# A change to a kernel

A Trainium2 kernel in raw Bass. Each change is traced through the code before it is run; then its result is given, and at the end why.

## The inputs

The reference program's inputs, by name, type and shape:

~~~text
x: float32 [16, 56, 512]
ctx_4096: float32 [16, 1500, 512]
L0_xattn_Wq: float32 [512, 512]
L0_xattn_bq: float32 [512]
L0_xattn_Wk: float32 [512, 512]
L0_xattn_bk: float32 [512]
L0_ffn_gate_w: float32 [16, 512]
L0_ffn_bias: float32 [16]
L0_ffn_Wg: float32 [16, 256, 512]
L0_ffn_Wu: float32 [16, 256, 512]
L0_ffn_Wd: float32 [16, 512, 256]
L0_ffn_Sg: float32 [256, 512]
L0_ffn_Su: float32 [256, 512]
L0_ffn_Sd: float32 [512, 256]
~~~

## The kernel

This version passes the check below. Parts that the changes do not touch are left out, as marked.

~~~python
import concourse.bass as bass
from concourse import mybir
from contextlib import ExitStack
import numpy as np
BATCH, TEXT, DIM = 16, 56, 512
CTX = 1500
EXPERTS, INNER, TOPK = 16, 256, 4
P = 128
KD = DIM // P
KI = INNER // P
PAIRS = BATCH // 2
HALF = P // 2
PAIR_TOKENS = 2 * TEXT
TOKENS = BATCH * TEXT
ROW_TILE = 125
ROW_TILES = CTX // ROW_TILE
SHIFT = P - ROW_TILE
GROUPS = 3
PER_GROUP = ROW_TILES // GROUPS
CHUNKS = 3
CHUNK = CTX // CHUNKS
SCALE = float(DIM) ** -0.5
EPS = 1e-5
REGION = 1024
TILES_MAX = -(-TOKENS // P)
DUMP = EXPERTS * REGION
WFREE = KD * 2 * INNER + KI * DIM
UP = KD * 2 * INNER
ROW = DIM + EXPERTS
SETS = 3
THIRDS = 3
THIRD = WFREE // THIRDS
LISTS = EXPERTS * TILES_MAX
TILES = 48
TABLES = 8
SHARED = TOKENS // P
T_TURNS, T_COL, T_EXPERT, T_PIECES, T_TURN, T_FIRST, T_LOAD, T_HALF = (i * TILES for i in range(TABLES))
C_ID, C_TRI, C_IOTA, C_REGION = 0, P, 2 * P, 2 * P + EXPERTS
C_VALID = C_REGION + EXPERTS
C_DUMP = C_VALID + 1
C_STEP = C_DUMP + TOPK
C_TOK = C_STEP + 1
C_THR = C_TOK + 1
C_ALL = C_THR + TILES_MAX
class Chain:
    def __init__(self, eng, sem):
        self.eng, self.sem, self.base, self.n = eng, sem, 0, 0
    def mark(self, ins):
        ins.then_inc(self.sem, 1)
        self.n += 1
    def link(self, ins):
        self.mark(ins)
        self.eng.wait_ge(self.sem, self.base + self.n)
    def body(self, start, i, per):
        self.base, self.n = start + i * per, 0
    def now(self):
        return self.base + self.n
def moe_attention_kernel(nc, x, ctx, ctx_t, wq, bq, wk, bk, gate_t, gate_b, experts, shared,
# ... lines 59 to 62 left out
    ALU, ACT, AX = mybir.AluOpType, mybir.ActivationFunctionType, mybir.AxisListType
    h_rows = nc.dram_tensor("h_rows", [TOKENS + P, ROW], fp32, kind="Internal").ap()
# ... lines 65 to 68 left out
    with es:
        def sb(name, shape, dt=fp32):
            return es.enter_context(nc.sbuf_tensor(name, shape, dt))
        def sem(name):
            return es.enter_context(nc.semaphore(name))
        def before(name, shape, later):
            with nc.sbuf_tensor(name, shape, fp32) as first:
                pass
            left = int(np.prod(shape[1:]))
            seconds = []
            for part, n, dt in later:
                seconds.append(sb(part, [P, n], dt))
                left -= n
            assert left >= 0
            if left:
                sb(f"{name}_rest", [P, left])
            return first, seconds
        with nc.sbuf_tensor("ctx_rows", [P, GROUPS, 2, PER_GROUP * DIM], fp32) as ctx_rows:
            with nc.sbuf_tensor("ctx_cols", [P, KD * 2 * CTX], fp32) as ctx_cols:
                with nc.sbuf_tensor("w_qk", [P, 2 * KD * DIM], fp32) as w_qk:
                    pass
                with nc.sbuf_tensor("w_qk_rest", [P, 2 * KD * DIM - WFREE], fp32):
                    with nc.sbuf_tensor("shared_hi", [P, WFREE], f32r) as shared_hi:
                        pass
        w_hi = sb("w_hi", [P, SETS * WFREE], f32r)
        w_lo = sb("w_lo", [P, SETS * WFREE], f32r)
        w_raw = sb("w_raw", [P, SETS * WFREE])
        sb("w_rest", [P, GROUPS * 2 * PER_GROUP * DIM + 2 * KD * CTX + 2 * KD * DIM - 3 * SETS * WFREE])
        xs = sb("xs", [P, PAIRS, DIM])
        w_fold = sb("w_fold", [P, KD, DIM])
        fold_cols = sb("fold_cols", [P, KD + 1])
        c_row = sb("c_row", [P, DIM])
        with nc.sbuf_tensor("shared_raw", [P, WFREE], fp32) as shared_raw:
# ... lines 102 to 174 left out
        behind = sb("behind", [P, 1])
        upto = sb("upto", [P, 1])
        dump_row = sb("dump_row", [P, 1])
        above = sb("above", [P, EXPERTS, TILES_MAX])
        n_tiles = sb("n_tiles", [P, EXPERTS])
        active = sb("active", [P, EXPERTS])
        tiles_upto = sb("tiles_upto", [P, EXPERTS])
        tiles_below = sb("tiles_below", [P, EXPERTS])
        turns_upto = sb("turns_upto", [P, EXPERTS])
        turns_below = sb("turns_below", [P, EXPERTS])
        over = sb("over", [P, EXPERTS])
        over_n = sb("over_n", [P, EXPERTS])
        over_on = sb("over_on", [P, EXPERTS])
        begun = sb("begun", [P, EXPERTS])
        begun_n = sb("begun_n", [P, EXPERTS])
        is_turn = sb("is_turn", [P, EXPERTS])
        is_turn_e = sb("is_turn_e", [P, EXPERTS])
        first_t = sb("first_t", [P, 1])
        end_t = sb("end_t", [P, 1])
        expert_t = sb("expert_t", [P, 1])
        col_t = sb("col_t", [P, 1])
        turn_t = sb("turn_t", [P, 1])
        size_t = sb("size_t", [P, 1])
        done_t = sb("done_t", [P, 1])
        share_t = sb("share_t", [P, THIRDS])
        ready_t = sb("ready_t", [P, THIRDS])
        thirds_t = sb("thirds_t", [P, 1])
        all_thirds = sb("all_thirds", [P, 1])
        all_turns = sb("all_turns", [P, 1])
        last_turn = sb("last_turn", [P, 1])
        is_first = sb("is_first", [P, 1])
        odd_t = sb("odd_t", [P, 1])
        halves = sb("halves", [P, TILES // 2])
        half_at = sb("half_at", [P, TILES // 2])
        none16 = sb("none16", [P, EXPERTS])
        tables = sb("tables", [P, TABLES])
        plan = sb("plan", [1, TABLES * TILES], i32)
        take_at = [sb(f"take_at{i}", [P, 1], i32) for i in range(2)]
        add_at = [sb(f"add_at{i}", [P, 1], i32) for i in range(2)]
        taken = [sb(f"taken{i}", [P, ROW]) for i in range(2)]
        taken_w = sb("taken_w", [P, 2])
        taken_hi = sb("taken_hi", [P, KD, P], f32r)
        taken_lo = sb("taken_lo", [P, KD, P], f32r)
        ident = cst[:, C_ID:C_ID + P]
        iota16 = cst[:, C_IOTA:C_IOTA + EXPERTS]
        valid = cst[:, C_VALID:C_VALID + 1]
        scores = es.enter_context(nc.psum_tensor("scores", [P, CHUNKS, 512], fp32))
        b3, b4, b5, b6, b7 = (es.enter_context(nc.psum_tensor(n, [P, 512], fp32))
# ... lines 223 to 244 left out
        raw_loaded, raw_ready, hi_ready, lo_ready = (sem(n) for n in ("raw_loaded", "raw_ready", "hi_ready", "lo_ready"))
        gathered, added, shared_taken = ([sem(f"{n}{i}") for i in range(2)] for n in ("gathered", "added", "shared_taken"))
        take_named, add_named = sem("take_named"), sem("add_named")
        tt_ready, taken_hi_ready, taken_lo_ready, w_ready = (sem(n) for n in ("tt_ready", "taken_hi_ready",
                                                                              "taken_lo_ready", "w_ready"))
        gu_ready, half_ready, gated_ready, z_rows_ready = (sem(n) for n in ("gu_ready", "half_ready", "gated_ready",
                                                                           "z_rows_ready"))
        zt_ready, zt_hi_ready, zt_lo_ready = sem("zt_ready"), sem("zt_hi_ready"), sem("zt_lo_ready")
        yt_ready, ysb_ready = sem("yt_ready"), sem("ysb_ready")
        folded_half = sem("folded_half")
        waited = sem("waited")
        dve_step, pool_step = sem("dve_step"), sem("pool_step")
        block = es.enter_context(nc.Block())
        def settle(eng):
            eng.sem_inc(waited, 1)
        def pair_of(turn):
            return (turn + PAIRS - 1) % PAIRS
        def load_x(eng, turn):
            for b in range(2):
                at = pair_of(turn) if isinstance(turn, int) else turn - 1
                done = x0_loaded if isinstance(turn, int) and turn == 0 else x_loaded
                eng.dma_start(xs[HALF * b:HALF * b + TEXT, bass.ds(turn, 1), :], x_v[b][:, bass.ds(at, 1), :]
                              ).then_inc(done, 16)
        def skip_of(turn):
            return SHIFT if isinstance(turn, int) and turn == 0 else 0
        def rows_in(turn):
            return ROW_TILE + skip_of(turn)
# ... lines 272 to 276 left out
        def entry(eng, table, at, most):
            return eng.value_load(plan[0:1, bass.ds(at + table, 1)], min_val=0, max_val=most)
        def inner_pairs(eng):
            return eng.value_load(plan[0:1, T_HALF:T_HALF + 1], min_val=TOKENS * TOPK // P // 2 - 2, max_val=TILES // 2 - 2)
# ... lines 281 to 283 left out
        def _(sp):
# ... lines 285 to 289 left out
            def load_cols(r, k):
                sp.dma_start(ctx_cols[:, k * 2 * CTX:(k + 1) * 2 * CTX],
                             ctx_t[bass.ds(r, 1), k, :, :].rearrange("a p n -> (a p) n")).then_inc(cols_loaded[k], 16)
            def load_rows(r, g, skip=0):
                for b in range(2):
                    rows = ctx_flat[bass.ds(r * (2 * CTX) + (b * CTX - skip * ROW_TILES), P * ROW_TILES), :]
                    sp.dma_start(ctx_rows[:, g, b, :],
                                 rows.rearrange("(p g c) d -> g p (c d)", g=GROUPS, c=PER_GROUP)[g]
                                 ).then_inc(rows_loaded[g], 16)
# ... lines 299 to 306 left out
            def reload_cols(r):
                for k in range(KD):
                    sp.wait_ge(cols_used, r * KD + (k + 1))
                    load_cols(r, k)
            def reload_rows(r):
                for g in range(GROUPS):
                    sp.wait_ge(rows_used, r * GROUPS + (g + 1))
                    load_rows(r, g)
# ... lines 315 to 319 left out
            def load_raw(k):
                e = entry(sp, T_LOAD, k, EXPERTS - 1)
                at = k % SETS * WFREE if isinstance(k, int) else sp.snap(k % SETS * WFREE, min_val=0,
                                                                        max_val=(SETS - 1) * WFREE)
                sp.dma_start(w_raw[:, bass.ds(at, WFREE)],
                             experts[bass.ds(e, 1), :, :].rearrange("a p n -> (a p) n")).then_inc(raw_loaded, 16)
                sp.wait_ge(raw_loaded, (k + 1) * 16)
                sp.sem_inc(raw_ready, THIRDS)
            for t in range(SHARED):
                if t == 0:
                    sp.wait_ge(h_stored, (PAIRS - 1) * 32 + 16)
                if t > 1:
                    sp.wait_ge(tt_ready, t - 1)
                if t == SHARED - 1:
                    sp.wait_ge(h_stored, PAIRS * 32 + 16)
# ... lines 335 to 341 left out
            n_turns = sp.value_load(plan[0:1, T_TURNS:T_TURNS + 1], min_val=TOPK, max_val=EXPERTS)
            with sp.Fori(SETS, n_turns) as k:
                sp.wait_ge(lo_ready, (k - (SETS - 1)) * THIRDS)
                settle(sp)
                load_raw(k)
        @block.gpsimd
        def _(pool):
            nc.gpsimd.memset(neg_half[:], -0.5).then_inc(pool_step, 1)
            nc.gpsimd.memset(zero_rows[:], 0.0).then_inc(init_ready, 1)
            pool.wait_ge(pool_step, 1)
            pool.wait_ge(init_ready, 1)
            for i in range(2):
                pool.dma_start(out[TOKENS + i * HALF:TOKENS + (i + 1) * HALF, :], zero_rows[0:HALF, 0:DIM]
                               ).then_inc(added[i], 16)
            def power(i):
                pool.wait_ge(var_ready, i + 1)
                nc.gpsimd.tensor_tensor(rstd[:], var_eps[:], neg_half[:], ALU.pow).then_inc(rstd_ready, 1)
            power(0)
            power(1)
            with pool.Fori(1, PAIRS - 1) as p:
                power(p * 2)
                power(p * 2 + 1)
            power(2 * PAIRS - 2)
            def add_shared(t):
                pool.wait_ge(ysb_ready, t + 1)
                nc.gpsimd.indirect_dma_start(
                    out[:, :], bass.IndirectOffsetOnAxis(ap=shared_at[:, t:t + 1], axis=0),
                    y_sb[:, t % 2 * DIM:(t % 2 + 1) * DIM], None, compute_op=ALU.add).then_inc(added[t % 2], 16)
            def gather(t, i):
                pool.wait_ge(take_named, t - (SHARED - 1))
                settle(pool)
                nc.gpsimd.indirect_dma_start(
                    taken[i][:, :], None, h_rows[:, :], bass.IndirectOffsetOnAxis(ap=take_at[i][:, 0:1], axis=0)
                    ).then_inc(gathered[i], 16)
            def add(t, i):
                first = entry(pool, T_FIRST, t - SHARED, TILES + SHARED)
                pool.wait_ge(added[0], pool.snap((first + 1) // 2 * 16 + 16, min_val=16, max_val=16 * TILES))
                settle(pool)
                pool.wait_ge(added[1], pool.snap(first // 2 * 16 + 16, min_val=16, max_val=16 * TILES))
                settle(pool)
                pool.wait_ge(add_named, t - (SHARED - 2))
                settle(pool)
                pool.wait_ge(ysb_ready, t + 1)
                settle(pool)
                nc.gpsimd.indirect_dma_start(
                    out[:, :], bass.IndirectOffsetOnAxis(ap=add_at[i][:, 0:1], axis=0), y_sb[:, i * DIM:(i + 1) * DIM],
                    None, compute_op=ALU.add).then_inc(added[i], 16)
            pool.wait_ge(shared_named, 1)
            power(2 * PAIRS - 1)
            pool.wait_ge(acc_stored, 2 * 32)
            add_shared(0)
            add_shared(1)
            add_shared(2)
            add_shared(3)
            pool.wait_ge(init_stored, 16)
            pool.wait_ge(h_stored, PAIRS * 32 + 16)
            pool.wait_ge(plan_ready, 1)
            n_inner = inner_pairs(pool)
            gather(SHARED, 1)
            gather(SHARED + 1, 0)
# ... lines 402 to 406 left out
            add_shared(6)
            with pool.Fori(0, n_inner - 1) as pair:
                for k in range(2):
                    t = pair * 2 + (SHARED + k)
# ... lines 411 to 416 left out
            for i in range(2):
                pool.wait_ge(added[i], n_inner * 16 + 48 + (SHARED + 1 - i) // 2 * 16)
        @block.tensor
        def _(pe):
            def transposes(bank, src):
                for k in range(KD):
                    last = nc.tensor.transpose(bank[:, k * P:(k + 1) * P], src[:, k * P:(k + 1) * P], ident)
                return last
            def x_transpose(p, bank):
                pe.wait_ge(xn_ready, p + 1)
                transposes(bank, xn).then_inc(xt_ready, 1)
# ... lines 428 to 444 left out
            def fold_c():
                for k in range(KD):
                    last = nc.tensor.matmul(b3[:, :], bk_sb[:, k:k + 1].to_broadcast([P, P]), wq_sb[:, k, :],
                                            start=(k == 0), stop=(k == KD - 1))
                last.then_inc(fold_ready, 1)
            def project(p):
                pe.wait_ge(xnt_ready, p + 1)
                for m in range(KD):
                    for k in range(KD):
                        last = nc.tensor.matmul(b7[:, m * P:(m + 1) * P], w_fold[:, k, m * P:(m + 1) * P],
                                                xn_t[:, k, :], start=(k == 0), stop=(k == KD - 1))
                last.then_inc(g_ready, 1)
# ... lines 457 to 469 left out
            def transpose_probs(p, g):
                bank = (b4, b5)[g % 2]
                if g == 0:
                    pe.wait_ge(probs_ready, p + 1)
                if g == 2:
                    pe.wait_ge(ptt_ready, p * GROUPS + 1)
                for c in range(PER_GROUP):
                    at, n = (g * PER_GROUP + c) * P + SHIFT - skip_of(p), rows_in(p)
                    last = nc.tensor.transpose(bank[0:n, c * P:(c + 1) * P], probs[:, at:at + n], ident)
                last.then_inc(pt_ready, 1)
            def attend(p, g):
                pe.wait_ge(ptt_ready, p * GROUPS + (g + 1))
                pe.wait_ge(rows_loaded[g], (p + 1) * 32)
                for c in range(PER_GROUP):
                    for b in range(2):
                        at = (g * PER_GROUP + c) * P + HALF * b
                        first, end = g + c == 0, g * PER_GROUP + c == ROW_TILES - 1
                        last = nc.tensor.matmul(b3[HALF * b:HALF * (b + 1), :],
                                                probs_t[0:rows_in(p), at:at + HALF],
                                                ctx_rows[0:rows_in(p), g, b, c * DIM:(c + 1) * DIM],
                                                start=first, stop=end)
                last.then_inc(rows_used, 1)
            def h_transpose(r, bank):
                pe.wait_ge(h_ready, r + 1)
                transposes(bank, h).then_inc(ht_ready, 1)
            def gate(r, bank):
                pe.wait_ge(htt_ready, r + 1)
                for k in range(KD):
                    last = nc.tensor.matmul(bank[:, 0:EXPERTS], h_t_now[:, k, :], gate_sb[:, k, :],
                                            start=(k == 0), stop=(k == KD - 1))
                last.then_inc(gate_ready, 1)
            def ranks(r):
                pe.wait_ge(mask_ready, r + 1)
                nc.tensor.matmul(scores[:, 0, 0:EXPERTS], tri[:], mask[:], start=True, stop=True)
                nc.tensor.matmul(scores[:, 0, EXPERTS:2 * EXPERTS], ones[:], mask[:], start=True, stop=True
                                 ).then_inc(rank_ready, 1)
            def fill_lists(r):
                pe.wait_ge(spread_ready, r + 1)
                for e in range(EXPERTS):
                    at = 2 * EXPERTS + e * 2 * TILES_MAX
                    last = nc.tensor.matmul(scores[:, 0, at:at + 2 * TILES_MAX], spread[:, e, :],
                                            named[:, e, :, :].rearrange("p j c -> p (j c)"), start=True, stop=True)
                last.then_inc(lists_ready, 1)
            def lay_tables():
                pe.wait_ge(tables_ready, 1)
                for i in range(TABLES):
                    last = nc.tensor.matmul(scores[0:1, 2, i * TILES:(i + 1) * TILES], tables[:, i:i + 1],
                                            ident[:, 0:TILES], start=True, stop=True)
                last.then_inc(table_rows_ready, 1)
# ... lines 519 to 570 left out
            def taken_transpose(t, i):
                pe.wait_ge(gathered[i], (t - SHARED) // 2 * 16 + 16)
                settle(pe)
                transposes(b4, taken[i]).then_inc(tt_ready, 1)
            def shared_transpose(t):
                pe.wait_ge(shared_taken[t % 2], t // 2 * 16 + 16)
                transposes(b4, taken[t % 2]).then_inc(tt_ready, 1)
            def part(bank, a, w, at, k, n, start=False, stop=False):
                return nc.tensor.matmul(bank, a[:, k, :], w[:, bass.ds(at + k * n, n)], start=start, stop=stop)
            def up_hi(t, i, hi, lo, at):
                pe.wait_ge(taken_hi_ready, t + 1)
                settle(pe)
                for k in range(KD):
                    part(tile_banks[i][:, :], taken_hi, hi, at, k, 2 * INNER, start=(k == 0))
                    part(tile_banks[i][:, :], taken_hi, lo, at, k, 2 * INNER)
            def up_lo(t, i, hi, at):
                pe.wait_ge(taken_lo_ready, t + 1)
                settle(pe)
                for k in range(KD):
                    last = part(tile_banks[i][:, :], taken_lo, hi, at, k, 2 * INNER, stop=(k == KD - 1))
                last.then_inc(gu_ready, 1)
            def z_transpose(t):
                pe.wait_ge(z_rows_ready, t + 1)
                settle(pe)
                for i in range(KI):
                    last = nc.tensor.transpose(b5[:, i * P:(i + 1) * P], z_rows[:, i * P:(i + 1) * P], ident)
                last.then_inc(zt_ready, 1)
# ... lines 598 to 611 left out
            def turn_of(t):
                turn = entry(pe, T_TURN, t - SHARED, EXPERTS - 1)
                return turn, pe.snap(turn % SETS * WFREE, min_val=0, max_val=(SETS - 1) * WFREE)
            def split_turn(turn):
                pe.wait_ge(lo_ready, turn * THIRDS + THIRDS)
                settle(pe)
            pe.wait_ge(ptt_ready, PAIRS * GROUPS)
            shared_transpose(0)
            attend(last_pair, 2)
            pe.wait_ge(rank_read, last_pair)
            pe.wait_ge(shared_lo_ready, THIRDS)
            up_hi(0, 0, shared_hi, shared_lo, 0)
            up_lo(0, 0, shared_hi, 0)
# ... lines 625 to 677 left out
            def held(register):
                return pe.snap(register, min_val=0, max_val=(SETS - 1) * WFREE)
# ... lines 680 to 698 left out
        def _(act):
            def copy_x_t(p, bank):
                act.wait_ge(xt_ready, p + 1)
                nc.scalar.copy(xn_t[:].rearrange("p k n -> p (k n)"), bank[:, :]).then_inc(xnt_ready, 1)
            def softmax(p):
                act.wait_ge(bias_ready, p + 1)
                nc.scalar.activation(probs_of_rows, scores[:, :, 0:CHUNK].rearrange("p n (c q) -> p n c q", q=ROW_TILE),
                                     ACT.Exp, bias=exp_bias[:], scale=SCALE, accum_out=row_sum[:]
                                     ).then_inc(probs_ready, 1)
            def copy_probs_t(p):
                for g in range(GROUPS):
                    act.wait_ge(pt_ready, p * GROUPS + (g + 1))
                    nc.scalar.copy(probs_t[0:rows_in(p), g * PER_GROUP * P:(g + 1) * PER_GROUP * P],
                                   (b4, b5)[g % 2][0:rows_in(p), :]).then_inc(ptt_ready, 1)
            def copy_h_t(r, bank):
                act.wait_ge(ht_ready, r + 2)
                nc.scalar.copy(h_t_now[:].rearrange("p k n -> p (k n)"), bank[:, :]).then_inc(htt_ready, 1)
            def store_h(r):
                act.wait_ge(weights_ready, r + 1)
                settle(act)
                for b in range(2):
                    at = r * PAIR_TOKENS + b * TEXT
                    if not isinstance(r, int):
                        at = act.snap(at, min_val=0, max_val=TOKENS - TEXT)
                    act.dma_start(h_rows[bass.ds(at, TEXT), :],
                                  h[HALF * b:HALF * b + TEXT, :]).then_inc(h_stored, 16)
            def gate_exp(r, bank):
                act.wait_ge(gate_ready, r + 1)
                nc.scalar.activation(g_exp[:], bank[:, 0:EXPERTS], ACT.Exp, scale=-1.0).then_inc(gexp_ready, 1)
            def store_acc(first, n):
                act.wait_ge(x1_ready, first + n)
                at = pair_of(first)
                for b in range(2):
                    act.dma_start(out_v[b][:, at:at + n, :], xs[HALF * b:HALF * b + TEXT, first:first + n, :]
                                  ).then_inc(acc_stored, 16)
# ... lines 734 to 767 left out
            def third_hi(at):
                nc.scalar.copy(w_hi[:, bass.ds(at, THIRD)], w_raw[:, bass.ds(at, THIRD)]).then_inc(hi_ready, 1)
            def thirds_hi(n):
                act.wait_ge(raw_ready, n + 1)
                settle(act)
                third_hi(act.snap(n % (SETS * THIRDS) * THIRD, min_val=0, max_val=(SETS * THIRDS - 1) * THIRD))
            def taken_to_hi(t):
                act.wait_ge(tt_ready, t + 1)
                settle(act)
                nc.scalar.copy(taken_hi[:].rearrange("p k n -> p (k n)"), b4[:, :]).then_inc(taken_hi_ready, 1)
            def half(t, i):
                act.wait_ge(gu_ready, t + 1)
                settle(act)
                nc.scalar.activation(half_tanh[:], tile_banks[i][:, 0:INNER], ACT.Tanh, scale=0.5).then_inc(half_ready, 1)
            def z_to_hi(t):
                act.wait_ge(zt_ready, t + 1)
                settle(act)
                nc.scalar.copy(zt_hi_cols[:], b5[:, 0:INNER]).then_inc(zt_hi_ready, 1)
            def keep_y(t, i):
                act.wait_ge(yt_ready, t + 1)
                settle(act)
                act.wait_ge(added[i], t // 2 * 16 + 16)
                settle(act)
                nc.scalar.copy(y_sb[:, i * DIM:(i + 1) * DIM], y_banks[i]).then_inc(ysb_ready, 1)
            def name_add(t, i):
                col = entry(act, T_COL, t - SHARED, LISTS + EXPERTS - 1)
                nc.scalar.copy(add_at[i][:], list_to[:, bass.ds(col, 1)]).then_inc(add_named, 1)
            done = act.alloc_register("act_thirds")
            act.reg_mov(done, THIRDS)
            def more_thirds(t):
                upto = entry(act, T_PIECES, t - SHARED, THIRDS * EXPERTS)
                with act.If_lt(done, upto):
                    act.wait_ge(yt_ready, t - 1)
                    settle(act)
                    with act.Fori(act.snap(done, min_val=0, max_val=THIRDS * EXPERTS), upto) as n:
                        thirds_hi(n)
                    act.reg_mov(done, upto)
# ... lines 805 to 831 left out
            act.wait_ge(rows_used, GROUPS * PAIRS)
            act.wait_ge(raw_ready, THIRDS)
            third_hi(0)
            z_to_hi(5)
# ... lines 836 to 842 left out
            def step(t, i):
                z_to_hi(t - 1)
                half(t, i)
                taken_to_hi(t + 1)
                keep_y(t - 2, i)
                if not isinstance(t, int):
                    name_add(t - 2, i)
                more_thirds(t + 1)
# ... lines 851 to 867 left out
        def _(dve):
            ch = Chain(dve, dve_step)
            def normalise(i, src, dst, done):
                settle(dve)
                ch.link(nc.vector.bn_stats(stats[:], src))
                settle(dve)
                ch.link(nc.vector.bn_aggr(mean_var[:], stats[:]))
                nc.vector.tensor_scalar_add(var_eps[:], mean_var[:, 1:2], EPS).then_inc(var_ready, 1)
                dve.wait_ge(rstd_ready, i + 1)
                nc.vector.tensor_scalar(dst, src, mean_var[:, 0:1], rstd[:], ALU.subtract, ALU.mult
                                        ).then_inc(done, 1)
            def pair_x(p):
                return xs[:, bass.ds(p, 1), :].rearrange("p a n -> p (a n)")
            def norm_x(p, i):
                if isinstance(p, int) and p == 0:
                    dve.wait_ge(pad_loaded, 32)
                    dve.wait_ge(x0_loaded, 32)
                else:
                    dve.wait_ge(x_loaded, p * 32)
                    dve.wait_ge(xt_ready, p)
                normalise(i, pair_x(p), xn[:, :], xn_ready)
            def finish_attention(r, i):
                dve.wait_ge(probs_ready, r + 1)
                ch.link(nc.vector.reciprocal(row_inv[:], row_sum[:]))
                dve.wait_ge(rows_used, (r + 1) * GROUPS)
                nc.vector.scalar_tensor_tensor(pair_x(r), b3[:, :], row_inv[:], pair_x(r), ALU.mult, ALU.add
                                               ).then_inc(x1_ready, 1)
                dve.wait_ge(x1_ready, r + 1)
                dve.wait_ge(h_stored, r * 32 + 16)
                dve.wait_ge(ht_ready, r + 1)
                normalise(i, pair_x(r), h[:, 0:DIM], h_ready)
            def score_max(p):
                dve.wait_ge(cols_used, (p + 1) * KD)
                ch.link(nc.vector.reduce_max(row_max[:], scores[:, :, 0:CHUNK], axis=AX.XY))
                ch.link(nc.vector.tensor_scalar(max_c[:], row_max[:], c_sb[:], -SCALE, ALU.add, ALU.mult))
                nc.vector.scalar_tensor_tensor(exp_bias[:], c_sb[:], SCALE, max_c[:], ALU.mult, ALU.add
                                               ).then_inc(bias_ready, 1)
            def add_g_bias(p):
                dve.wait_ge(g_ready, p + 1)
                nc.vector.tensor_tensor(g_t[:], b7[:, :].rearrange("p (k n) -> p k n", k=KD),
                                        fold_cols[:, 0:KD].unsqueeze(2).to_broadcast([P, KD, P]), ALU.add
                                        ).then_inc(gt_ready, 1)
            def row_bias(p):
                dve.wait_ge(xn_ready, p + 1)
                ch.link(nc.vector.scalar_tensor_tensor(c_products[:], xn[:], 1.0,
                                                       c_row[:], ALU.mult, ALU.mult, accum_out=c_sum[:]))
                ch.link(nc.vector.tensor_tensor(c_sb[:], c_sum[:], fold_cols[:, KD:], ALU.add))
            def pick(r):
# ... lines 916 to 927 left out
                ch.link(nc.vector.reduce_sum(picked[:], onehot[:].rearrange("p k e -> p e k"), axis=AX.X))
                nc.vector.tensor_scalar(mask[:], picked[:], valid, None, ALU.mult).then_inc(mask_ready, 1)
            def weigh(r):
                ch.link(nc.vector.reduce_sum(w_sum[:], top[:, 0:TOPK], axis=AX.X))
                ch.link(nc.vector.tensor_scalar_add(w_inv[:], w_sum[:], 1e-20))
                ch.link(nc.vector.reciprocal(w_sum[:], w_inv[:]))
                ch.link(nc.vector.tensor_scalar(w_half[:], top[:, 0:TOPK], w_sum[:], 0.5, ALU.mult, ALU.mult))
                ch.link(nc.vector.tensor_tensor(weighted[:], onehot[:],
                                                w_half[:].unsqueeze(2).to_broadcast([P, TOPK, EXPERTS]), ALU.mult))
                nc.vector.reduce_sum(h[:, DIM:ROW], weighted[:].rearrange("p k e -> p e k"), axis=AX.X
                                     ).then_inc(weights_ready, 1)
# ... lines 939 to 951 left out
            def enter(r):
                for c in range(2):
                    ch.mark(nc.vector.tensor_scalar(named[:, :, :, c], in_tile[:],
                                                    token_parts[:, bass.ds(r, 1), c:c + 1].rearrange("p a c -> p (a c)"),
                                                    None, ALU.mult))
                nc.vector.tensor_tensor(spread[:], place_b[:].unsqueeze(2).to_broadcast([P, EXPERTS, P]),
                                        iota_b[:].unsqueeze(1).to_broadcast([P, EXPERTS, P]), ALU.is_equal
                                        ).then_inc(spread_ready, 1)
            def take_lists(r):
                dve.wait_ge(lists_ready, r + 1)
                ch.mark(nc.vector.tensor_tensor(lists[:].rearrange("p l c -> p (l c)"), lists[:].rearrange("p l c -> p (l c)"),
                                                scores[:, 0, 2 * EXPERTS:2 * EXPERTS + 2 * LISTS], ALU.add))
                dve.wait_ge(dve_step, ch.now())
                dve.sem_inc(rank_read, 1)
# ... lines 966 to 970 left out
            ch.mark(nc.vector.scalar_tensor_tensor(
                iota128[:].rearrange("p (a b) -> p a b", b=EXPERTS),
                iota16[:, 0:P // EXPERTS].unsqueeze(2).to_broadcast([P, P // EXPERTS, EXPERTS]), float(EXPERTS),
                iota16.unsqueeze(1).to_broadcast([P, P // EXPERTS, EXPERTS]), ALU.mult, ALU.add))
            nc.vector.memset(none16[:], 0.0)
            ch.mark(nc.vector.reduce_sum(behind[:], cst[:, C_TRI:C_TRI + P], axis=AX.X))
            for i in range(PAIRS):
                ch.link(nc.vector.tensor_scalar_add(token[:, i:i + 1], cst[:, C_TOK:C_TOK + 1],
                                                    float(i * PAIR_TOKENS)))
            ch.link(nc.vector.tensor_scalar(half_at[:], iota128[:, 0:TILES // 2], 2.0, 4.0, ALU.mult, ALU.add))
            ch.mark(nc.vector.tensor_scalar_add(iota_b[:], iota128[:], 1.0))
            ch.mark(nc.vector.tensor_scalar(upto[:], behind[:], -1.0, float(P - 1), ALU.mult, ALU.add))
            ch.link(nc.vector.tensor_scalar_add(dump_row[:], behind[:], float(TOKENS + P)))
            ch.link(nc.vector.tensor_scalar(early[:], upto[:], float(PAIR_TOKENS), float(TOKENS), ALU.is_lt, ALU.mult))
            ch.link(nc.vector.tensor_scalar(shared_place[:], cst[:, C_THR:C_ALL], upto[:], -float(PAIR_TOKENS), ALU.add,
                                            ALU.add))
            ch.link(nc.vector.tensor_tensor(shared_place[:, 0:1], shared_place[:, 0:1], early[:], ALU.add))
            nc.vector.tensor_copy(shared_at[:], shared_place[:]).then_inc(shared_named, 1)
            for rows in (list_at, list_to):
                ch.mark(nc.vector.tensor_scalar(rows[:, LISTS:], dump_row[:].to_broadcast([P, EXPERTS]), -float(P), None,
                                                ALU.add))
            wide = [P, PAIRS, TILES_MAX]
            ch.link(nc.vector.tensor_tensor(token_over[:], token[:].unsqueeze(2).to_broadcast(wide),
                                            cst[:, C_THR:C_ALL].unsqueeze(1).to_broadcast(wide), ALU.is_ge))
            ch.link(nc.vector.reduce_sum(token_parts[:, :, 0], token_over[:], axis=AX.X))
            ch.link(nc.vector.scalar_tensor_tensor(token_parts[:, :, 1], token_parts[:, :, 0], -float(P), token[:],
                                                   ALU.mult, ALU.add))
            ch.mark(nc.vector.tensor_scalar_add(token_parts[:, :, 1], token_parts[:, :, 1], float(P)))
            ch.link(nc.vector.memset(probs_slots[:, :, :, 0:SHIFT], 0.0))
            norm_x(0, 0)
# ... lines 1001 to 1016 left out
            def body(p):
                finish_attention(p - 1, p * 2)
                if not isinstance(p, int):
                    norm_x(p + 1, p * 2 + 1)
                score_max(p)
                pick(p - 1)
                weigh(p - 1)
                if not isinstance(p, int):
                    add_g_bias(p + 1)
                    row_bias(p + 1)
            dve.wait_ge(shared_loaded, 16)
            for n in range(THIRDS):
                dve.wait_ge(shared_hi_ready, n + 1)
                nc.vector.tensor_tensor(shared_lo[:, n * THIRD:(n + 1) * THIRD], shared_raw[:, n * THIRD:(n + 1) * THIRD],
                                        shared_hi[:, n * THIRD:(n + 1) * THIRD], ALU.subtract
                                        ).then_inc(shared_lo_ready, 1)
            start, per = ch.now(), 32
# ... lines 1034 to 1040 left out
            def list_rows():
                ch.link(nc.vector.tensor_scalar(empty[:], lists[:, :, 0], 0.5, None, ALU.is_lt))
                ch.mark(nc.vector.tensor_scalar(fill[:], empty[:], dump_row[:], -float(P), ALU.mult, ALU.add))
                ch.link(nc.vector.scalar_tensor_tensor(raw_at[:], lists[:, :, 0], float(P), lists[:, :, 1], ALU.mult, ALU.add))
                ch.mark(nc.vector.tensor_tensor(list_at[:, 0:LISTS], raw_at[:], fill[:], ALU.add))
                ch.link(nc.vector.tensor_tensor(place_at[:], raw_at[:], fill[:], ALU.add))
                ch.link(nc.vector.tensor_scalar(wrapped[:], place_at[:], float(PAIR_TOKENS), float(TOKENS), ALU.is_lt, ALU.mult))
                ch.link(nc.vector.scalar_tensor_tensor(wrapped[:], empty[:], float(PAIR_TOKENS), wrapped[:], ALU.mult, ALU.add))
                ch.mark(nc.vector.scalar_tensor_tensor(list_to[:, 0:LISTS], place_at[:], -float(PAIR_TOKENS), wrapped[:], ALU.add,
                                                       ALU.add))
                dve.wait_ge(dve_step, ch.now())
                dve.sem_inc(list_named, 1)
            def count_tiles():
                wide = [P, EXPERTS, TILES_MAX]
                ch.link(nc.vector.tensor_tensor(above[:], base[:].unsqueeze(2).to_broadcast(wide),
                                                cst[:, C_THR:C_ALL].unsqueeze(1).to_broadcast(wide), ALU.is_gt))
                ch.link(nc.vector.reduce_sum(n_tiles[:], above[:], axis=AX.X))
                ch.mark(nc.vector.tensor_scalar_min(active[:], n_tiles[:], 1.0))
                ch.link(nc.vector.tensor_tensor_scan(tiles_upto[:], none16[:], n_tiles[:], 0.0, ALU.add, ALU.add))
                ch.mark(nc.vector.tensor_tensor(tiles_below[:], tiles_upto[:], n_tiles[:], ALU.subtract))
                ch.link(nc.vector.tensor_tensor_scan(turns_upto[:], none16[:], active[:], 0.0, ALU.add, ALU.add))
                ch.link(nc.vector.tensor_tensor(turns_below[:], turns_upto[:], active[:], ALU.subtract))
            def find_turns():
                ch.mark(nc.vector.tensor_scalar(over[:], tiles_upto[:], upto[:], None, ALU.is_le))
                ch.mark(nc.vector.tensor_scalar(begun[:], tiles_below[:], upto[:], None, ALU.is_le))
                ch.link(nc.vector.tensor_scalar(is_turn[:], turns_below[:], upto[:], None, ALU.is_equal))
                ch.mark(nc.vector.reduce_sum(expert_t[:], over[:], axis=AX.X))
                ch.mark(nc.vector.tensor_tensor(over_n[:], over[:], n_tiles[:], ALU.mult))
                ch.mark(nc.vector.tensor_tensor(over_on[:], over[:], active[:], ALU.mult))
                ch.mark(nc.vector.tensor_tensor(begun_n[:], begun[:], n_tiles[:], ALU.mult))
                ch.link(nc.vector.tensor_tensor(is_turn_e[:], is_turn[:], active[:], ALU.mult))
                ch.mark(nc.vector.reduce_sum(first_t[:], over_n[:], axis=AX.X))
                ch.mark(nc.vector.reduce_sum(turn_t[:], over_on[:], axis=AX.X))
                ch.mark(nc.vector.reduce_sum(end_t[:], begun_n[:], axis=AX.X))
                ch.mark(nc.vector.reduce_sum(all_turns[:], active[:], axis=AX.X))
            def fill_tables():
                ch.link(nc.vector.tensor_tensor(is_turn_e[:], is_turn_e[:], iota16, ALU.mult))
                ch.mark(nc.vector.scalar_tensor_tensor(col_t[:], expert_t[:], float(TILES_MAX), upto[:], ALU.mult, ALU.add))
                ch.mark(nc.vector.tensor_tensor(size_t[:], end_t[:], first_t[:], ALU.subtract))
                ch.mark(nc.vector.tensor_tensor(done_t[:], upto[:], first_t[:], ALU.subtract))
                ch.mark(nc.vector.tensor_scalar_add(last_turn[:], all_turns[:], -1.0))
                ch.mark(nc.vector.tensor_scalar(all_thirds[:], all_turns[:], float(THIRDS), None, ALU.mult))
                ch.mark(nc.vector.tensor_tensor(is_first[:], first_t[:], upto[:], ALU.is_equal))
                ch.link(nc.vector.tensor_scalar(halves[:], half_at[:], tiles_upto[:, EXPERTS - 1:EXPERTS], None, ALU.is_lt))
                ch.mark(nc.vector.tensor_scalar(share_t[:], iota16[:, 1:1 + THIRDS], size_t[:], 1.0 / THIRDS, ALU.mult, ALU.mult))
                ch.mark(nc.vector.tensor_scalar_add(done_t[:], done_t[:], 1.25))
                ch.mark(nc.vector.tensor_tensor(tables[:, 1:2], col_t[:], first_t[:], ALU.subtract))
                ch.mark(nc.vector.tensor_scalar_min(tables[:, 2:3], expert_t[:], float(EXPERTS - 1)))
                ch.mark(nc.vector.tensor_tensor(tables[:, 4:5], turn_t[:], last_turn[:], ALU.min))
                ch.mark(nc.vector.scalar_tensor_tensor(tables[:, 5:6], first_t[:], float(SHARED), is_first[:], ALU.add, ALU.mult))
                ch.mark(nc.vector.reduce_sum(tables[:, 6:7], is_turn_e[:], axis=AX.X))
                ch.mark(nc.vector.reduce_sum(tables[:, 7:8], halves[:], axis=AX.X))
                ch.link(nc.vector.tensor_copy(tables[:, 0:1], all_turns[:]))
                ch.link(nc.vector.tensor_scalar(ready_t[:], share_t[:], done_t[:], None, ALU.is_le))
                ch.link(nc.vector.reduce_sum(thirds_t[:], ready_t[:], axis=AX.X))
                ch.link(nc.vector.scalar_tensor_tensor(thirds_t[:], turn_t[:], float(THIRDS), thirds_t[:], ALU.mult, ALU.add))
                ch.link(nc.vector.tensor_scalar_add(thirds_t[:], thirds_t[:], float(THIRDS)))
                ch.mark(nc.vector.tensor_tensor(tables[:, 3:4], thirds_t[:], all_thirds[:], ALU.min))
                dve.wait_ge(dve_step, ch.now())
                dve.sem_inc(tables_ready, 1)
            def third_lo(at):
                nc.vector.tensor_tensor(w_lo[:, bass.ds(at, THIRD)], w_raw[:, bass.ds(at, THIRD)],
                                        w_hi[:, bass.ds(at, THIRD)], ALU.subtract).then_inc(lo_ready, 1)
            done = dve.alloc_register("dve_thirds")
            dve.reg_mov(done, THIRDS)
            def more_thirds(t):
                upto_t = entry(dve, T_PIECES, t - SHARED, THIRDS * EXPERTS)
                with dve.If_lt(done, upto_t):
                    with dve.Fori(dve.snap(done, min_val=0, max_val=THIRDS * EXPERTS), upto_t) as n:
                        dve.wait_ge(hi_ready, n + 1)
                        settle(dve)
                        third_lo(dve.snap(n % (SETS * THIRDS) * THIRD, min_val=0, max_val=(SETS * THIRDS - 1) * THIRD))
                    dve.reg_mov(done, upto_t)
            def taken_to_lo(t):
                dve.wait_ge(taken_hi_ready, t + 1)
                settle(dve)
                nc.vector.tensor_tensor(taken_lo[:].rearrange("p k n -> p (k n)"), b4[:, :],
                                        taken_hi[:].rearrange("p k n -> p (k n)"), ALU.subtract
                                        ).then_inc(taken_lo_ready, 1)
            def name_take(t, i):
                col = entry(dve, T_COL, t - SHARED, LISTS + EXPERTS - 1)
                nc.vector.tensor_copy(take_at[i][:], list_at[:, bass.ds(col, 1)]).then_inc(take_named, 1)
            def take_weight(t, i):
                e = entry(dve, T_EXPERT, t - SHARED, EXPERTS - 1)
                nc.vector.tensor_copy(taken_w[:, i:i + 1], taken[i][:, bass.ds(e + DIM, 1)]).then_inc(w_ready, 1)
            def z_to_lo(t):
                dve.wait_ge(zt_hi_ready, t + 1)
                settle(dve)
                nc.vector.tensor_tensor(zt_lo_cols[:], b5[:, 0:INNER], zt_hi_cols[:], ALU.subtract
                                        ).then_inc(zt_lo_ready, 1)
            def silu_rows(t, i):
                gate_rows(t, i)
                dve.wait_ge(w_ready, t - (SHARED - 1))
                settle(dve)
                dve.wait_ge(gated_ready, t + 1)
                settle(dve)
                nc.vector.scalar_tensor_tensor(z_rows[:], gated_rows[:], taken_w[:, i:i + 1], tile_banks[i][:, INNER:], ALU.mult,
                                               ALU.mult).then_inc(z_rows_ready, 1)
            def shared_silu(t):
                gate_rows(t, t % 2)
                dve.wait_ge(gated_ready, t + 1)
                nc.vector.scalar_tensor_tensor(z_rows[:], gated_rows[:], 0.5, tile_banks[t % 2][:, INNER:], ALU.mult,
                                               ALU.mult).then_inc(z_rows_ready, 1)
            def gate_rows(t, i):
                dve.wait_ge(half_ready, t + 1)
                settle(dve)
                nc.vector.scalar_tensor_tensor(gated_rows[:], half_tanh[:], 1.0, tile_banks[i][:, 0:INNER], ALU.add,
                                               ALU.mult).then_inc(gated_ready, 1)
# ... lines 1149 to 1153 left out
            take_lists(last_pair - 1)
            taken_to_lo(0)
            finish_attention(last_pair, 2 * PAIRS - 1)
            shared_silu(0)
            taken_to_lo(1)
            z_to_lo(0)
            shared_silu(1)
            taken_to_lo(2)
            pick(last_pair)
            weigh(last_pair)
            z_to_lo(1)
            rank_rows(last_pair)
            shared_silu(2)
            taken_to_lo(3)
            z_to_lo(2)
            count_tiles()
            find_turns()
            shared_silu(3)
            taken_to_lo(4)
            fill_tables()
            z_to_lo(3)
# ... lines 1175 to 1177 left out
            shared_silu(4)
            taken_to_lo(5)
            z_to_lo(4)
            take_lists(last_pair)
            list_rows()
            dve.wait_ge(plan_ready, 1)
            name_take(SHARED, 1)
            shared_silu(5)
            taken_to_lo(6)
            name_take(SHARED + 1, 0)
            dve.wait_ge(hi_ready, 1)
            third_lo(0)
            z_to_lo(5)
            dve.wait_ge(hi_ready, 2)
            third_lo(THIRD)
            shared_silu(6)
            dve.wait_ge(hi_ready, THIRDS)
            third_lo(2 * THIRD)
            n_inner = inner_pairs(dve)
            taken_to_lo(SHARED)
            take_weight(SHARED, 1)
            name_take(SHARED + 2, 1)
            def step(t, i):
                z_to_lo(t - 1)
                silu_rows(t, i)
                taken_to_lo(t + 1)
                take_weight(t + 1, 1 - i)
                name_take(t + 3, 1 - i)
                more_thirds(t + 1)
            more_thirds(SHARED)
            step(SHARED, 1)
            with dve.Fori(0, n_inner + 1) as pair:
                for k in range(2):
                    step(pair * 2 + (SHARED + 1 + k), k)
            t = n_inner * 2 + (SHARED + 3)
            z_to_lo(t - 1)
            silu_rows(t, 0)
            z_to_lo(t)
def _constants():
    q = np.arange(P)
    c = np.zeros((P, C_ALL), np.float32)
    c[:, C_ID:C_ID + P] = np.eye(P)
    c[:, C_TRI:C_TRI + P] = q[:, None] < q[None, :]
    c[:, C_IOTA:C_IOTA + EXPERTS] = np.arange(EXPERTS)
    c[:, C_REGION:C_REGION + EXPERTS] = np.arange(EXPERTS) * REGION
    real = (q % HALF) < TEXT
# ... lines 1224 to 1229 left out
    lists = np.zeros((P, DUMP // P, 2), np.int32)
    lists[:, :, 0] = TOKENS + np.arange(DUMP // P)[None, :] % P
    return c, lists.reshape(P, -1), np.zeros((HALF - TEXT, PAIRS, DIM), np.float32)
def kernel(**inputs):
# ... lines 1234 to 1238 left out
    def split(w):
        return w.reshape(KD, P, -1).transpose(1, 0, 2)
    def expert(wg, wu, wd):
        gu = np.stack([wg.swapaxes(-1, -2), wu.swapaxes(-1, -2)], -2)
        lead = gu.shape[:-3]
        gu = np.moveaxis(gu.reshape(*lead, KD, P, 2 * INNER), -3, -2).reshape(*lead, P, -1)
        dn = wd.swapaxes(-1, -2).reshape(*lead, KI, P, DIM)
        dn = np.moveaxis(dn, -3, -2).reshape(*lead, P, -1)
        return np.concatenate([gu, dn], -1)
# ... lines 1248 to 1259 left out
    for name, v in arrays.items():
        v = np.ascontiguousarray(v)
        ins[f"in_{name}"] = v
        aps[name] = nc.dram_tensor(f"in_{name}", v.shape, mybir.dt.from_np(v.dtype), kind="ExternalInput").ap()
    out = nc.dram_tensor("out_0", [TOKENS + P, DIM], mybir.dt.float32, kind="ExternalOutput").ap()
# ... lines 1265 to 1270 left out
~~~

## The check

Each version is built for the chip and then run in the instruction-level simulator with its race detector on. The run must end, and the outputs must be finite and agree with the reference within bounds. A version can fail by a data race, a semaphore race, a deadlock, NaN or inf, wrong values, a read of memory that it has not written, or a refusal by the build. The simulator fills memory that was never written with NaN and refuses most reads of bytes that still belong to an earlier tile.

## Change 1, to the kernel above

~~~diff
--- before.py
+++ after.py
@@ -194,11 +194,12 @@
         expert_t = sb("expert_t", [P, 1])
         col_t = sb("col_t", [P, 1])
         turn_t = sb("turn_t", [P, 1])
-        size_t = sb("size_t", [P, 1])
-        done_t = sb("done_t", [P, 1])
-        share_t = sb("share_t", [P, THIRDS])
-        ready_t = sb("ready_t", [P, THIRDS])
-        thirds_t = sb("thirds_t", [P, 1])
+        is_last = sb("is_last", [P, 1])
+        per_tile = sb("per_tile", [P, 1])
+        rate_t = sb("rate_t", [P, 1])
+        line_t = sb("line_t", [P, 1])
+        need_t = sb("need_t", [P, 1])
+        most_t = sb("most_t", [P, 1])
         all_thirds = sb("all_thirds", [P, 1])
         all_turns = sb("all_turns", [P, 1])
         last_turn = sb("last_turn", [P, 1])
@@ -369,6 +370,8 @@
                     y_sb[:, t % 2 * DIM:(t % 2 + 1) * DIM], None, compute_op=ALU.add).then_inc(added[t % 2], 16)
             def gather(t, i):
                 pool.wait_ge(take_named, t - (SHARED - 1))
+                settle(pool)
+                pool.wait_ge(tt_ready, t - 1)
                 settle(pool)
                 nc.gpsimd.indirect_dma_start(
                     taken[i][:, :], None, h_rows[:, :], bass.IndirectOffsetOnAxis(ap=take_at[i][:, 0:1], axis=0)
@@ -1076,14 +1079,16 @@
             def fill_tables():
                 ch.link(nc.vector.tensor_tensor(is_turn_e[:], is_turn_e[:], iota16, ALU.mult))
                 ch.mark(nc.vector.scalar_tensor_tensor(col_t[:], expert_t[:], float(TILES_MAX), upto[:], ALU.mult, ALU.add))
-                ch.mark(nc.vector.tensor_tensor(size_t[:], end_t[:], first_t[:], ALU.subtract))
-                ch.mark(nc.vector.tensor_tensor(done_t[:], upto[:], first_t[:], ALU.subtract))
+                ch.mark(nc.vector.tensor_scalar(is_last[:], end_t[:], -1.0, upto[:], ALU.add, ALU.is_equal))
+                ch.mark(nc.vector.reciprocal(per_tile[:], tiles_upto[:, EXPERTS - 1:EXPERTS]))
                 ch.mark(nc.vector.tensor_scalar_add(last_turn[:], all_turns[:], -1.0))
                 ch.mark(nc.vector.tensor_scalar(all_thirds[:], all_turns[:], float(THIRDS), None, ALU.mult))
                 ch.mark(nc.vector.tensor_tensor(is_first[:], first_t[:], upto[:], ALU.is_equal))
+                ch.link(nc.vector.tensor_tensor(rate_t[:], all_thirds[:], per_tile[:], ALU.mult))
                 ch.link(nc.vector.tensor_scalar(halves[:], half_at[:], tiles_upto[:, EXPERTS - 1:EXPERTS], None, ALU.is_lt))
-                ch.mark(nc.vector.tensor_scalar(share_t[:], iota16[:, 1:1 + THIRDS], size_t[:], 1.0 / THIRDS, ALU.mult, ALU.mult))
-                ch.mark(nc.vector.tensor_scalar_add(done_t[:], done_t[:], 1.25))
+                ch.mark(nc.vector.scalar_tensor_tensor(line_t[:], upto[:], 1.0, rate_t[:], ALU.add, ALU.mult))
+                ch.mark(nc.vector.tensor_tensor(need_t[:], turn_t[:], is_last[:], ALU.add))
+                ch.mark(nc.vector.tensor_tensor(most_t[:], turn_t[:], is_first[:], ALU.subtract))
                 ch.mark(nc.vector.tensor_tensor(tables[:, 1:2], col_t[:], first_t[:], ALU.subtract))
                 ch.mark(nc.vector.tensor_scalar_min(tables[:, 2:3], expert_t[:], float(EXPERTS - 1)))
                 ch.mark(nc.vector.tensor_tensor(tables[:, 4:5], turn_t[:], last_turn[:], ALU.min))
@@ -1091,11 +1096,11 @@
                 ch.mark(nc.vector.reduce_sum(tables[:, 6:7], is_turn_e[:], axis=AX.X))
                 ch.mark(nc.vector.reduce_sum(tables[:, 7:8], halves[:], axis=AX.X))
                 ch.link(nc.vector.tensor_copy(tables[:, 0:1], all_turns[:]))
-                ch.link(nc.vector.tensor_scalar(ready_t[:], share_t[:], done_t[:], None, ALU.is_le))
-                ch.link(nc.vector.reduce_sum(thirds_t[:], ready_t[:], axis=AX.X))
-                ch.link(nc.vector.scalar_tensor_tensor(thirds_t[:], turn_t[:], float(THIRDS), thirds_t[:], ALU.mult, ALU.add))
-                ch.link(nc.vector.tensor_scalar_add(thirds_t[:], thirds_t[:], float(THIRDS)))
-                ch.mark(nc.vector.tensor_tensor(tables[:, 3:4], thirds_t[:], all_thirds[:], ALU.min))
+                ch.mark(nc.vector.tensor_scalar(need_t[:], need_t[:], float(THIRDS), float(THIRDS), ALU.mult, ALU.add))
+                ch.link(nc.vector.tensor_scalar(most_t[:], most_t[:], float(THIRDS), float(SETS * THIRDS), ALU.mult, ALU.add))
+                ch.link(nc.vector.scalar_tensor_tensor(line_t[:], line_t[:], float(THIRDS + 1), most_t[:], ALU.add, ALU.min))
+                ch.link(nc.vector.tensor_tensor(line_t[:], line_t[:], need_t[:], ALU.max))
+                ch.mark(nc.vector.tensor_tensor(tables[:, 3:4], line_t[:], all_thirds[:], ALU.min))
                 dve.wait_ge(dve_step, ch.now())
                 dve.sem_inc(tables_ready, 1)
             def third_lo(at):
@@ -1121,6 +1126,10 @@
                 col = entry(dve, T_COL, t - SHARED, LISTS + EXPERTS - 1)
                 nc.vector.tensor_copy(take_at[i][:], list_at[:, bass.ds(col, 1)]).then_inc(take_named, 1)
             def take_weight(t, i):
+                dve.wait_ge(gathered[i], (t - SHARED) // 2 * 16 + 16)
+                settle(dve)
+                dve.wait_ge(z_rows_ready, t - 1)
+                settle(dve)
                 e = entry(dve, T_EXPERT, t - SHARED, EXPERTS - 1)
                 nc.vector.tensor_copy(taken_w[:, i:i + 1], taken[i][:, bass.ds(e + DIM, 1)]).then_inc(w_ready, 1)
             def z_to_lo(t):
@@ -1194,15 +1203,15 @@
             dve.wait_ge(hi_ready, THIRDS)
             third_lo(2 * THIRD)
             n_inner = inner_pairs(dve)
-            taken_to_lo(SHARED)
             take_weight(SHARED, 1)
             name_take(SHARED + 2, 1)
+            taken_to_lo(SHARED)
             def step(t, i):
+                take_weight(t + 1, 1 - i)
+                name_take(t + 3, 1 - i)
                 z_to_lo(t - 1)
                 silu_rows(t, i)
                 taken_to_lo(t + 1)
-                take_weight(t + 1, 1 - i)
-                name_take(t + 3, 1 - i)
                 more_thirds(t + 1)
             more_thirds(SHARED)
             step(SHARED, 1)
~~~

### Trace

1. The diff in order.
- Declarations: `size_t`, `done_t`, `share_t`, `ready_t`, `thirds_t` go. `is_last`, `per_tile`, `rate_t`, `line_t`, `need_t`, `most_t` come, each [P, 1] fp32.
- `gather`: gains `pool.wait_ge(tt_ready, t - 1)` and a `settle`. It touches `taken[i]`.
- `fill_tables`, first part: `is_last` and `per_tile` replace `size_t` and `done_t`; a linked `rate_t` is inserted before `halves`; `line_t`, `need_t`, `most_t` replace `share_t` and the 1.25 step.
- `fill_tables`, second part: a new formula for `tables[:, 3:4]`, read as T_PIECES.
- `take_weight`: waits on `gathered[i]` and `z_rows_ready`, then reads `taken[i]` and writes `taken_w`.
- Vector order: `take_weight` and `name_take` move ahead of `taken_to_lo(SHARED)`, and to the front of `step`.

2. Declarations. Old: 1+1+3+3+1 = 9 floats per partition. New: 6. The float count does not grow. No printed line still names a removed tensor.

3. `gather`. Does the new wait hang? `gather(7, 1)` asks for `tt_ready` ≥ 6, that is, the transposes of tiles 0 to 5. Tile 5 is the last earlier user of `taken[1]`, so the wait frees the right buffer. `gather(8, 0)` asks for 7, tiles 0 to 6, and tile 6 used `taken[0]`. For a middle t = 20 the wait is 19, tiles 0 to 18, and tile 18 shares the slot. None of these transposes depends on the gather being issued. The pool lines at 402 to 406 and 411 to 416 are left out, so their order is not judged; no cycle shows in the printed lines.

4. `take_weight` and the reorder. In `step(7, 1)` the call is `take_weight(8, 0)`. It waits for `gathered[0]` ≥ (8 - 7) // 2 * 16 + 16 = 16, the first gather into slot 0, and for `z_rows_ready` ≥ 7. Shared tiles 0 to 6 have given 7 increments by then, issued earlier on the same queue. The second wait protects `taken_w[:, 0:1]`: in `step(t)` the reader of slot 1-i was the silu of t-1, whose completion gives count t, and the argument t+1 makes the wait exactly t. At t = 8 the call is `take_weight(9, 1)`: `gathered[1]` ≥ 32, `z_rows_ready` ≥ 8.

5. Does `name_take(t + 3, 1 - i)` overwrite `take_at` under a gather? Gather t+1 is the last reader of `take_at[1 - i]`, and `take_weight(t + 1, 1 - i)` has just waited for its full count. That agrees with the Trainium skill's DMA page, where only the full 16 means all has landed. The transpose formerly implied by `taken_to_lo(t + 1)` before the naming is now supplied by the `tt_ready` wait in `gather`. The remaining reader is `take_weight` itself: the next overwrite of `taken` needs the later `take_named`, which is incremented by the following instruction on the in-order Vector queue.

6. Is `gather(t + 1)` reachable when `step(t)` waits at its front? Its name came in `step(t - 2)`, and its `tt_ready` ≥ t is met by the transpose of t-1, which the previous step already passed through `taken_to_lo`. No wait of the Vector engine on itself appears.

7. The chain in `fill_tables`. `link` issues the instruction, marks it, then waits for everything marked so far. `mark` does not wait. So an instruction inside `link` is itself unprotected against marks issued since the preceding link.

8. Issue order, numbering the increments from the entry of the function:
- 1: `ch.link` of `is_turn_e`, wait for 1. This also covers the marks of `find_turns`, `all_turns`, `first_t`, `end_t` and `turn_t` among them.
- 2: mark `col_t`.
- 3: mark `is_last`, reading `end_t` and `upto`.
- 4: mark `per_tile`, written by `nc.vector.reciprocal(per_tile[:], ...)`.
- 5: mark `last_turn`.
- 6: mark `all_thirds`, written from `all_turns`.
- 7: mark `is_first`.
- 8: `ch.link(nc.vector.tensor_tensor(rate_t[:], all_thirds[:], per_tile[:], ALU.mult))`. The wait for 8 comes after the issue.

9. Does anything order increments 4 and 6 before the reads at 8? The only wait since entry is the one for 1. No `dve.wait_ge` stands between `all_thirds` and `rate_t`; only `is_first` does. So the Vector engine reads `all_thirds` and `per_tile` with no wait on their writers. The Trainium skill's VectorE page says that the DRAIN does not make a same-engine read-after-write safe and that a semaphore is needed. It also reports that one intervening op removed staleness in the measured case, and `is_first` is such an op; but that is an observed timing, not a semaphore order, and the check looks for accesses that nothing orders.

10. Does the neighbouring code show the old version in the same position? In the old list the first link after these marks was `halves`, which reads `half_at` and `tiles_upto`, both settled earlier; every reader of a fresh mark (among them `share_t`, the step on `done_t`, the min with `last_turn`) came after its wait. `find_turns` is built alike: `is_turn` is the link and reads neither `over` nor `begun`. The inserted line is therefore the first in this sequence to read a fresh mark inside a link. The suspicion stands.

11. The rest of `fill_tables`. `halves` comes after the wait for 8 and its own link waits for 9. `line_t`, `need_t` and `most_t` read `rate_t`, `turn_t`, `is_last` and `is_first`, all behind waits. The in-place `need_t` and `most_t` follow the link on `tables[:, 0:1]`; `line_t` then reads `most_t` behind a link, and each later step is linked. These are orderly.

12. Legality and values. The new operands are [P, 1] fp32 in SBUF, and pointer scalars such as `upto[:]` have forms already used. The pieces are a line with bounds: at a first tile of turn 2 the cap is 3 * (2 - 1) + 9 = 12 and the floor 9, at least the 3 * turn + 3 that a turn needs. The line is fractional, and the conversion into `plan` is in lines left out; that is not judged.

13. Weighing. The gather and weight moves carry their own waits. The fault met with certainty on every schedule is the unordered read of `all_thirds` and `per_tile` by `rate_t`: it is straight-line code executed once in any run. If the read were stale, `per_tile` or `all_thirds` could carry NaN from memory never written, but the unordered access comes first. The forecast is a data race report on these buffers.

Verdict before the run: it fails with a data race (chance of passing: 5 in 100).

### Result

The version failed with a data race.

~~~text
RaceCondition: Single-core race (core 0)
READ(all_thirds) without proper synchronization with prior op WRITE(all_thirds) which is DVE instruction #410, but this READ is only synchronized with DVE instructions through #405.
Prior Instruction I-3272 : DVE TensorScalarPtr out=[dt.float32@all_thirds_set:[[1, 128], [1, 1]]] in=[dt.float32@all_turns_set:[[1, 128], [1, 1]], 3] op0=AluOpType.mult reverse0=False op1=AluOpType.bypass reverse1=False apply_transpose=False is_tensor_scalar_addr=False is_scalar_tensor_tensor=False is_tensor_tensor_scan=False negate_second_output=False  update:S[dve_step]++1
Current Instruction I-3274 : DVE TensorTensor out=[dt.float32@rate_t_set:[[1, 128], [1, 1]]] in=[dt.float32@all_thirds_set:[[1, 128], [1, 1]], dt.float32@per_tile_set:[[1, 128], [1, 1]]] op=AluOpType.mult  update:S[dve_step]++1
~~~

## Trying a fix

Step 9 found it: the message's read in I-3274 is `rate_t`, and the write, DVE #410 (I-3272), is `all_thirds`, ordered only through #405. A repair must wait for both fresh inputs before `rate_t` issues; linking `is_first`, the line just above, does so.

~~~diff
--- before.py
+++ after.py
@@ -1084,5 +1084,5 @@
                 ch.mark(nc.vector.tensor_scalar_add(last_turn[:], all_turns[:], -1.0))
                 ch.mark(nc.vector.tensor_scalar(all_thirds[:], all_turns[:], float(THIRDS), None, ALU.mult))
-                ch.mark(nc.vector.tensor_tensor(is_first[:], first_t[:], upto[:], ALU.is_equal))
+                ch.link(nc.vector.tensor_tensor(is_first[:], first_t[:], upto[:], ALU.is_equal))
                 ch.link(nc.vector.tensor_tensor(rate_t[:], all_thirds[:], per_tile[:], ALU.mult))
                 ch.link(nc.vector.tensor_scalar(halves[:], half_at[:], tiles_upto[:, EXPERTS - 1:EXPERTS], None, ALU.is_lt))
~~~

The link waits for all seven increments since entry, so `all_thirds` and `per_tile` are complete before `rate_t` reads them. The increment count and space stay equal, and later readers already stand behind links. The remaining risk is a second fault hidden so far: the moved `take_weight` wait against the left-out Pool order, or the fractional `line_t` on its way into `plan`. The printed waits and bounds look sound, so a pass is likelier than not. Chance of passing: 77 in 100.

The patched version passed the check.

The pass confirms that waiting before `rate_t` closes the race, and that the forecast's two risks, of which the Pool order rests on left-out lines, did not fail the check; the patched version was not run on a chip. The patch cures the fault and keeps the whole change. It gives up the overlap of `rate_t` with the marks before it. Issuing `rate_t` after the link on `halves` would serve too, with one link fewer.

## Why change 1 failed

The rule comes from the code of `Chain`: `link` issues its instruction before it waits, so only what follows is protected. Before the change, the first link after these marks was `halves`, whose inputs were settled, and its wait stood before every reader of them. The Trainium skill's VectorE page asks for a semaphore but saw one intervening op remove the staleness; `is_first` intervenes here, so harm on a chip is unclear and not run.

The trace in hindsight. The forecast was right, and steps 7 to 9 decided it. Step 11 slips in saying that each later step is linked: the last line, which writes `tables[:, 3:4]`, is a `ch.mark`. That is harmless, because its inputs are behind links and `dve.wait_ge(dve_step, ch.now())` follows it. The last sentence of step 6 holds only for waits on later work, since `take_weight` waits on `z_rows_ready`, which the Vector engine itself increments earlier. The trace also saw that the read of `per_tile` is unordered, which the message does not report; the patched version orders both reads. Step 9 rightly kept the page's intervening-op remark apart from a semaphore order. Steps 3 and 12 left the pool order and the conversion into `plan` to lines not printed. The pass settles for the simulated run that the new gather waits do not hang and that the fractional piece line gives acceptable values.

To carry over. When an instruction is inserted after a `ch.mark` line with no wait in between, check whether it reads anything that mark writes. Issuing it as `ch.link` does not help: its own wait comes after it has issued and protects only what follows.
